# A change to a kernel

A Trainium2 kernel in Tile for eight cores. Each change is traced through the code before it is run; then its result is given, and at the end why.

## The inputs

From the reference program:

~~~python
kernel_name = 'mk_adaln_d1_jaxref_r8_597daf'
~~~

The reference program's inputs, by name, type and shape, before any split over the cores:

~~~text
L0_attn_x: bfloat16 [4, 512, 128]
L0_attn_emb_weight: bfloat16 [32, 16]
L0_attn_qkv_w: bfloat16 [3072, 128]
L0_attn_o_w: bfloat16 [128, 1024]
L0_ffn_router_w: bfloat16 [160, 128]
L0_ffn_expert_bias: bfloat16 [160]
L0_ffn_w_gate: bfloat16 [160, 64, 128]
L0_ffn_w_down: bfloat16 [160, 128, 64]
L0_ffn_w_gate_shared: bfloat16 [64, 128]
L0_ffn_w_down_shared: bfloat16 [128, 64]
L0_c: bfloat16 [4, 128]
L0_wmod: bfloat16 [128, 768]
~~~

## The kernel

This version passes the check below.

~~~python
import numpy as np
import ml_dtypes
from concourse import mybir
import concourse.bass as bass
BF = mybir.dt.bfloat16
F32 = mybir.dt.float32
I32 = mybir.dt.int32
AF = mybir.ActivationFunctionType
OP = mybir.AluOpType
AX = mybir.AxisListType
OKSUM = 128 * 32 + 16 * 512
LOWS = [0, 1, 2, 3, 4, 5, 6, 7, 8, 12, 16, 23, 32, 46, 64, 91]
def input_shard_spec():
    return {
        "L0_attn_x": (("core_a", "core_b"), None, None),
        "L0_c": (("core_a", "core_b"), None),
    }
def _bucket(rel):
    a = abs(rel)
    b = max(k for k in range(16) if LOWS[k] <= a)
    return b + (16 if rel > 0 else 0)
def _bias_select():
    d = np.zeros((2, 32, 512), np.float32)
    for half, s in ((0, 1), (1, -1)):
        far = 31 if s > 0 else 15
        for n in range(511):
            d[half, _bucket(s * (255 - n)), n] += 1.0
            d[half, far, n] -= 1.0
    return d
def kernel(tc, ins, outs):
    nc = tc.nc
    bf16 = ml_dtypes.bfloat16
    eye = np.eye(128, dtype=np.float32)
    c_sel = nc.inline_tensor(_bias_select().astype(bf16), name="c_sel")
    c_perm = nc.inline_tensor(np.stack([np.concatenate([eye[::-1], eye], 1), np.concatenate([eye, eye[::-1]], 1)]).astype(bf16), name="c_perm")
    c_eye = nc.inline_tensor(eye.astype(bf16), name="c_eye")
    c_selx = nc.inline_tensor(np.repeat(eye[0:32, 0:32], 64, axis=1).astype(bf16), name="c_selx")
    c_eye32 = nc.inline_tensor(eye, name="c_eye32")
    x = ins["L0_attn_x"]
    cv = ins["L0_c"]
    wmod = ins["L0_wmod"]
    qkv = ins["L0_attn_qkv_w"]
    o_w = ins["L0_attn_o_w"]
    emb = ins["L0_attn_emb_weight"]
    rw = ins["L0_ffn_router_w"]
    eb = ins["L0_ffn_expert_bias"]
    wg = ins["L0_ffn_w_gate"].rearrange("e i h -> (e i) h")
    wd = ins["L0_ffn_w_down"]
    wgs = ins["L0_ffn_w_gate_shared"]
    wds = ins["L0_ffn_w_down_shared"]
    b_dram = nc.dram_tensor("b_scr", [16, 512], F32)
    e_dram = nc.dram_tensor("e_scr", [16, 512], BF)
    c_dram = [nc.dram_tensor(f"c_scr{t}", [160, 128], BF) for t in range(2)]
    from contextlib import ExitStack
    ET = mybir.EngineType
    with ExitStack() as st:
        cst = st.enter_context(tc.sbuf_pool(name="cst", bufs=1))
        wrk = st.enter_context(tc.sbuf_pool(name="wrk", bufs=3))
        prg = st.enter_context(tc.sbuf_pool(name="prg", bufs=6))
        srg = st.enter_context(tc.sbuf_pool(name="srg", bufs=20))
        big = st.enter_context(tc.psum_pool(name="big", bufs=2))
        st.enter_context(tc.manual_schedule(engines={ET.PE, ET.Activation, ET.DVE, ET.Pool, ET.SP}))
        st_a = ExitStack()
        epl = st_a.enter_context(tc.sbuf_pool(name="epl", bufs=1))
        pp = st.enter_context(tc.psum_pool(name="pp", bufs=1))
        wup = cst.tile([128, 512], BF, name="wup")
        nc.vector.memset(wup[:], 0.0)
        pe_half = nc.tensor.snap(nc.tensor.partition_id() % 2)
        xt = cst.tile([128, 4, 128], BF, name="xt")
        nc.sync.dma_start(out=xt[:], in_=x[0].rearrange("(a p) d -> p a d", p=128))
        cT = cst.tile([128, 1], BF, name="cT")
        nc.scalar.dma_start(out=cT[:], in_=cv.rearrange("o d -> d o"))
        nc.scalar.preload_act_table_set("natural_log_exp_and_others")
        sel = cst.tile([32, 2, 512], BF, name="sel")
        nc.gpsimd.dma_start(out=sel[:], in_=c_sel.rearrange("o p f -> p o f"))
        em = cst.tile([32, 16], BF, name="em")
        nc.gpsimd.dma_start(out=em[:], in_=emb[:, :])
        p_half = nc.gpsimd.snap(nc.gpsimd.partition_id() % 2)
        perm = cst.tile([128, 256], BF, name="perm")
        nc.gpsimd.dma_start(out=perm[:], in_=c_perm[bass.ds(p_half, 1), :, :].rearrange("o p f -> p (o f)"))
        wm = cst.tile([128, 768], BF, name="wm")
        nc.sync.dma_start(out=wm[:], in_=wmod[:, :])
        wq = cst.tile([128, 3072], BF, name="wq")
        for j in range(3):
            nc.sync.dma_start_transpose(out=wq[:, 1024 * j:1024 * j + 1024].unsqueeze(1), in_=qkv[1024 * j:1024 * j + 1024, :])
        wgT = cst.tile([128, 10240], BF, name="wgT")
        wdD = cst.tile([128, 20480], BF, name="wdD")
        owT = cst.tile([128, 8, 128], BF, name="owT")
        rwT = cst.tile([128, 160], BF, name="rwT")
        wgsT = cst.tile([128, 64], BF, name="wgsT")
        xres = cst.tile([128, 2, 128], BF, name="xres")
        def fuse_wd(eng, k):
            o = 1 if k >= 8 else 0
            blk = wdD[64:128, 2048 * k:2048 * k + 2048].rearrange("p (k r) -> p k r", r=256)
            eng.tensor_copy(blk[:, :, o:o + 128], blk[:, :, o + 127:o + 255])
        def wd_ap(p):
            c = 256 * p + (1 if p >= 64 else 0)
            return wdD[:, c:c + 128]
        def warm(pool, tag, n):
            wps = pool.tile([128, 512], F32, name="wps", tag=tag)
            for _ in range(n):
                nc.tensor.matmul(wps[:], lhsT=wup[:, 0:128], rhs=wup[:], start=True, stop=True)
        one_k = cst.tile([1, 128], BF, name="one_k")
        one_c = cst.tile([128, 1], F32, name="one_c")
        madd = cst.tile([128, 4], F32, name="madd")
        V = cst.tile([128, 4, 16, 65], BF, name="V")
        nc.vector.memset(one_k[:], 1.0)
        eps = cst.tile([128, 1], F32, name="eps")
        nc.vector.memset(eps[:], 1e-5)
        nhalf = cst.tile([128, 4], F32, name="nhalf")
        nc.vector.memset(nhalf[:], -0.5)
        nc.vector.memset(one_c[:], 1.0)
        nc.vector.memset(madd[:], 0.0)
        nc.vector.memset(madd[:, 1::2], 1.0)
        nc.vector.memset(V[:, :, :, 64:65], 1.0)
        cex = cst.tile([128, 1], F32, name="cex")
        crec = cst.tile([128, 1], F32, name="crec")
        sc32 = cst.tile([128, 1], F32, name="sc32")
        schl = cst.tile([128, 2], BF, name="schl")
        schl_b = cst.tile([128, 2, 128], BF, name="schl_b")
        modg = cst.tile([128, 2, 128], F32, name="modg")
        gsgn = cst.tile([128, 2, 128], F32, name="gsgn")
        gate = cst.tile([128, 2, 128], F32, name="gate")
        modc = cst.tile([128, 4], F32, name="modc")
        st1 = cst.tile([128, 4, 6], F32, name="st1")
        mv1 = cst.tile([128, 4, 2], F32, name="mv1")
        rs1 = cst.tile([128, 4], F32, name="rs1")
        xn = cst.tile([128, 4, 128], BF, name="xn")
        hT = cst.tile([128, 512], BF, name="hT")
        hTq = cst.tile([128, 256], BF, name="hTq")
        warm(big, "big", 3)
        e_ps = pp.tile([16, 512], F32, name="e_ps", tag="a")
        nc.tensor.matmul(e_ps[:], lhsT=em[:], rhs=sel[:, bass.ds(pe_half, 1), :].rearrange("p o f -> p (o f)"), start=True, stop=True)
        warm(big, "big", 1)
        e_sb = cst.tile([16, 512], BF, name="e_sb")
        nc.scalar.activation(cex[:], cT[:], AF.Exp, scale=-1.0)
        for a in range(4):
            nc.vector.bn_stats(st1[:, a, :], xt[:, a, :])
        for a in range(4):
            nc.vector.bn_aggr(mv1[:, a, :], st1[:, a, :])
        nc.vector.tensor_scalar(cex[:], cex[:], 1.0, None, OP.add)
        nc.vector.reciprocal(crec[:], cex[:])
        nc.vector.tensor_mul(sc32[:], cT[:], crec[:])
        nc.vector.tensor_copy(schl[:, 0:1], sc32[:])
        nc.vector.tensor_sub(schl[:, 1:2], sc32[:], schl[:, 0:1])
        nc.scalar.activation(rs1[:], mv1[:, :, 1], AF.Ln, bias=eps[:])
        nc.scalar.activation(rs1[:], rs1[:], AF.Exp, scale=-0.5)
        nc.scalar.activation(e_sb[:], e_ps[:], AF.Exp)
        nc.gpsimd.dma_start(out=e_dram[:, :], in_=e_sb[:])
        nc.gpsimd.tensor_scalar(schl_b[:], schl[:].unsqueeze(2).to_broadcast([128, 2, 128]), 2.0, None, OP.mult)
        modc_ps = pp.tile([128, 4], F32, name="modc_ps", tag="k")
        for n, j in enumerate((0, 1, 3, 4)):
            for z in range(2):
                nc.tensor.matmul(modc_ps[:, n:n + 1], lhsT=wm[:, 128 * j:128 * j + 128], rhs=schl[:, z:z + 1], start=(z == 0), stop=(z == 1))
        warm(big, "big", 1)
        wps = big.tile([128, 512], F32, name="wps", tag="big")
        nc.tensor.matmul(wps[:, 0:256], lhsT=wup[:, 0:128], rhs=wup[:, 0:256], start=True, stop=True)
        nmr = cst.tile([128, 1], F32, name="nmr")
        nc.vector.tensor_scalar(nmr[:], mv1[:, 3, 0:1], rs1[:, 3:4], -1.0, OP.mult, OP.mult)
        for a in range(3):
            nc.vector.tensor_scalar(xn[:, a, :], xt[:, a, :], mv1[:, a, 0:1], rs1[:, a:a + 1], OP.subtract, OP.mult)
        nc.scalar.activation(xn[:, 3, :], xt[:, 3, :], AF.Identity, scale=rs1[:, 3:4], bias=nmr[:])
        nc.vector.tensor_add(modc[:], modc_ps[:], madd[:])
        hq_ps = pp.tile([128, 256], F32, name="hq_ps", tag="q")
        h_ps = [pp.tile([128, 256], F32, name=f"h_ps{z}", tag="va"[z]) for z in range(2)]
        for a in range(4):
            xa = xn[:, bass.ds(pe_half * (3 - 2 * a) + a, 1), :].rearrange("p o d -> p (o d)")
            if a < 2:
                nc.tensor.matmul(hq_ps[:, 128 * a:128 * a + 128], lhsT=xa, rhs=perm[:, 128:256], start=True, stop=True)
            nc.tensor.matmul(h_ps[a // 2][:, 128 * (a % 2):128 * (a % 2) + 128], lhsT=xa, rhs=perm[:, 0:128], start=True, stop=True)
        warm(big, "big", 1)
        nc.scalar.activation(hTq[:], hq_ps[:], AF.Identity, scale=modc[:, 1:2], bias=modc[:, 0:1])
        for z in range(2):
            nc.vector.tensor_scalar(hT[:, 256 * z:256 * z + 256], h_ps[z][:], modc[:, 1:2], modc[:, 0:1], OP.mult, OP.add)
        idn = cst.tile([128, 128], BF, name="idn")
        nc.sync.dma_start(out=idn[:], in_=c_eye[:, :])
        idn32 = cst.tile([128, 128], F32, name="idn32")
        nc.sync.dma_start(out=idn32[:], in_=c_eye32[:, :])
        ebias = cst.tile([1, 160], BF, name="ebias")
        nc.sync.dma_start(out=ebias[:], in_=eb[:].unsqueeze(0))
        wds_n = cst.tile([128, 64], BF, name="wds_n")
        nc.sync.dma_start(out=wds_n[:], in_=wds[:, :])
        selx = cst.tile([32, 32, 64], BF, name="selx")
        nc.sync.dma_start(out=selx[:].rearrange("p e i -> p (e i)"), in_=c_selx[:, :])
        E = epl.tile([128, 16, 384], BF, name="E")
        base = e_dram[:, :]
        for g in range(4):
            src = bass.AP(base.tensor, 4 * g * 512, [[1, 128], [512, 4], [1, 384]])
            nc.sync.dma_start(out=E[:, 4 * g:4 * g + 4, :], in_=src)
        nc.sync.dma_start_transpose(out=owT[:], in_=o_w[:, :])
        s_half = nc.sync.snap(nc.sync.partition_id() % 2)
        nc.sync.dma_start_transpose(out=rwT[:].unsqueeze(1), in_=rw[:, :])
        nc.sync.dma_start_transpose(out=wgsT[:].unsqueeze(1), in_=wgs[:, :])
        for t in range(2):
            nc.sync.dma_start(out=xres[:, t, :], in_=x[0, bass.ds(s_half * (384 - 256 * t) + 128 * t, 128), :])
        nc.sync.dma_start_transpose(out=wgT[:].unsqueeze(1), in_=wg[:, :])
        wd_flat = wd[:, :, :]
        def load_wd(c, n):
            nc.sync.dma_start_transpose(
                out=wdD[:, c:c + n].unsqueeze(1),
                in_=bass.AP(wd_flat.tensor, 64 * (c - (c == 16384)), [[64, n], [1, 128]]))
        load_wd(0, 8192)
        load_wd(8192, 5120)
        load_wd(13312, 3072)
        QT = cst.tile([128, 8, 256], BF, name="QT")
        KT = cst.tile([128, 8, 512], BF, name="KT")
        aT = cst.tile([128, 8, 2, 128], BF, name="aT")
        rec = cst.tile([128, 8, 2, 2, 1], F32, name="rec")
        Pt, Av, As, Tp, Sp = {}, {}, {}, {}, {}
        ORD = [(1, 0, 2, 3), (2, 1, 0, 3)]
        def evac(eng, out, in_):
            if eng is nc.scalar:
                nc.scalar.activation(out, in_, AF.Copy)
            else:
                eng.tensor_copy(out, in_)
        def proj_q(p, eng=nc.vector):
            q_ps = pp.tile([128, 256], F32, name="q_ps", tag="v" if p == 1 else "q")
            nc.tensor.matmul(q_ps[:], lhsT=wq[:, 128 * p:128 * p + 128], rhs=hTq[:], start=True, stop=True)
            evac(eng, QT[:, p, :], q_ps[:])
        def proj_k(p):
            k_ps = pp.tile([128, 512], F32, name="k_ps", tag="k")
            nc.tensor.matmul(k_ps[:], lhsT=wq[:, 1024 + 128 * p:1024 + 128 * p + 128], rhs=hT[:], start=True, stop=True)
            nc.vector.tensor_copy(KT[:, p, :], k_ps[:])
        def proj_v(a, g, eng, tag="v"):
            v_ps = pp.tile([128, 8, 64], F32, name="v_ps", tag=tag)
            nc.tensor.matmul(v_ps[:], lhsT=hT[:, 128 * a:128 * a + 128], rhs=wq[:, 2048 + 512 * g:2048 + 512 * g + 512], start=True, stop=True)
            pend.append((eng, V[:, a, 8 * g:8 * g + 8, 0:64], v_ps[:]))
        pend = []
        def evac_v():
            while pend:
                evac(*pend.pop(0))
        def scores(i, slots=range(4)):
            t, p = divmod(i, 8)
            if i not in Sp:
                Sp[i] = big.tile([128, 2, 4, 128], F32, name="s_ps", tag="big")
                Pt[i] = prg.tile([128, 2, 4, 128], BF, name="P", tag="p2")
            for s_ in slots:
                ka = ORD[t][s_]
                for h in range(2):
                    nc.tensor.matmul(
                        Sp[i][:, h, s_, :],
                        lhsT=KT[64 * h:64 * h + 64, p, 128 * ka:128 * ka + 128],
                        rhs=QT[64 * h:64 * h + 64, p, 128 * t:128 * t + 128], start=True, stop=True)
        def expo(i, a=0, b=4):
            nc.scalar.activation(Pt[i][:, :, a:b, :], Sp[i][:, :, a:b, :], AF.Exp, scale=0.125)
        def emul(i):
            t, p = divmod(i, 8)
            P = Pt[i]
            Eb = E[:, 2 * p:2 * p + 2, :].rearrange("p h (s q) -> p h s q", q=128)
            if i < 5:
                nc.gpsimd.tensor_mul(P[:, :, 0:2, :], P[:, :, 0:2, :], Eb[:, :, 0:2, :])
            elif t == 0:
                nc.gpsimd.tensor_mul(P[:, :, 0, :], P[:, :, 0, :], Eb[:, :, 0, :])
            else:
                nc.gpsimd.tensor_mul(P[:, :, 0, :], P[:, :, 0, :], Eb[:, :, 0, :])
        def emul_v(i):
            t, p = divmod(i, 8)
            P = Pt[i]
            Eb = E[:, 2 * p:2 * p + 2, :].rearrange("p h (s q) -> p h s q", q=128)
            b = 3 if t else 2
            nc.vector.tensor_mul(P[:, :, 1:b, :], P[:, :, 1:b, :], Eb[:, :, 1:b, :])
        def av_mm(i):
            t, p = divmod(i, 8)
            P = Pt[i]
            avb = pp.tile([128, 512], F32, name="av", tag="v" if i >= 8 and i % 2 else "a")
            av = avb[:, 0:130].rearrange("p (h d) -> p h d", h=2)
            Av[i] = av
            if i >= 5:
                nc.tensor.matmul(avb[:, 256:512], lhsT=wup[:, 0:128], rhs=wup[:, 0:256], start=True, stop=True)
            for h in range(2):
                for n, s_ in enumerate((3, 2, 1, 0)):
                    nc.tensor.matmul(av[:, h, :], lhsT=P[:, h, s_, :], rhs=V[:, ORD[t][s_], 2 * p + h, :], start=(n == 0), stop=(n == 3))
        def norm(i):
            t, p = divmod(i, 8)
            av = Av[i]
            nc.vector.reciprocal(rec[:, p, t], av[:, :, 64:65])
            As[i] = wrk.tile([128, 2, 64], BF, name="a_sb")
            nc.vector.tensor_mul(As[i][:], av[:, :, 0:64], rec[:, p, t].to_broadcast([128, 2, 64]))
        def transp_mm(i, a_sb):
            t_ps = pp.tile([128, 128], F32, name="t_ps", tag="q")
            nc.tensor.matmul(t_ps[:], lhsT=a_sb[:].rearrange("p h d -> p (h d)"), rhs=perm[:, 128:256], start=True, stop=True)
            Tp[i] = t_ps
        def transp_evac(i, eng):
            t, p = divmod(i, 8)
            evac(eng, aT[:, p, t, :], Tp[i][:])
        rga = cst.tile([128, 128], F32, name="rga")
        xdg = cst.tile([128, 2, 128], F32, name="xdg")
        rw32 = cst.tile([128, 160], F32, name="rw32")
        wdsT = cst.tile([64, 128], BF, name="wdsT")
        cntE = cst.tile([16, 1], F32, name="cntE")
        ejk = cst.tile([16, 512], BF, name="ejk")
        lok = cst.tile([128, 32], F32, name="lok")
        cnt = cst.tile([128, 1], F32, name="cnt")
        okf = cst.tile([1, 1], I32, name="okf")
        att, xps, lgp, cbp, acc, Su, Ct = {}, {}, {}, {}, {}, {}, {}
        def gates():
            modg_ps = pp.tile([128, 2, 128], F32, name="modg_ps", tag="a")
            for n, j in enumerate((2, 5)):
                for z in range(2):
                    nc.tensor.matmul(modg_ps[:, n, :], lhsT=schl_b[:, z, :], rhs=wm[:, 128 * j:128 * j + 128], start=(z == 0), stop=(z == 1))
            nc.scalar.activation(modg[:], modg_ps[:], AF.Copy)
        def gate_ops(k, z):
            if z == 0:
                nc.gpsimd.tensor_scalar(gsgn[:, k, :], modg[:, k, :], 0.0, -0.5, OP.is_ge, OP.add)
            if z == 1:
                nc.gpsimd.tensor_mul(gate[:, k, :], modg[:, k, :], gsgn[:, k, :])
            if z == 2:
                nc.gpsimd.tensor_scalar(gate[:, k, :], gate[:, k, :], 0.25, 2.0, OP.max, OP.mult)
            if z == 3:
                nc.gpsimd.tensor_mul(gate[:, k, :], gate[:, k, :], gsgn[:, k, :])
        def aside(i):
            if i in (1, 2, 3):
                gate_ops(0, i - 1)
            if i == 6:
                nc.scalar.activation(rga[:], gate[:, 0, :], AF.Ln, scale=0.25)
                nc.scalar.activation(rga[:], rga[:], AF.Exp, scale=-1.0)
            if i == 7:
                gate_ops(0, 3)
            if i == 8:
                nc.gpsimd.tensor_mul(rga[:], rga[:], gsgn[:, 0, :])
            if i == 9:
                nc.gpsimd.tensor_mul(xdg[:], xres[:], rga[:].unsqueeze(1).to_broadcast([128, 2, 128]))
            if i == 10:
                nc.gpsimd.tensor_copy(rw32[:], rwT[:])
            if i == 8:
                ds_ps = pp.tile([64, 128], BF, name="ds_ps", tag="k")
                nc.tensor.transpose(ds_ps[:], wds_n[:], idn[:])
                nc.vector.tensor_copy(wdsT[:], ds_ps[:])
        x1 = cst.tile([128, 2, 128], F32, name="x1")
        st2 = cst.tile([128, 2, 6], F32, name="st2")
        mv2 = cst.tile([128, 2, 2], F32, name="mv2")
        rs2 = cst.tile([128, 2], F32, name="rs2")
        xn2 = cst.tile([128, 2, 128], F32, name="xn2")
        hhi = cst.tile([128, 2, 128], BF, name="hhi")
        hfu = cst.tile([128, 2, 128], F32, name="hfu")
        prb = cst.tile([128, 2, 160], F32, name="prb")
        prz = cst.tile([128, 2, 160], F32, name="prz")
        msk = prz
        mx8 = cst.tile([128, 2, 8], F32, name="mx8")
        sm = cst.tile([128, 2], F32, name="sm")
        rsm = cst.tile([128, 2], F32, name="rsm")
        cmb = cst.tile([128, 2, 160], BF, name="cmb")
        cbT = cst.tile([128, 2, 128], BF, name="cbT")
        cb0 = cst.tile([32, 2, 128], BF, name="cb0")
        ssh = cst.tile([64, 2, 128], BF, name="ssh")
        xsh = cst.tile([128, 2, 128], F32, name="xsh")
        yt = hfu
        NS = 16
        def ptile(shape, dt, name):
            return pp.tile(shape, dt, name=name, tag="k")
        def oproj(t, ps):
            if t not in att:
                att[t] = pp.tile([128, 128], F32, name=f"att{t}", tag="ka"[t])
            for p in ps:
                nc.tensor.matmul(att[t][:], lhsT=aT[:, p, t, :], rhs=owT[:, p, :], start=(p == 0), stop=False)
            if 7 in ps:
                nc.tensor.matmul(att[t][:], lhsT=idn32[:], rhs=xdg[:, t, :], start=False, stop=True)
        def x1_stage(t):
            nc.vector.tensor_mul(x1[:, t, :], att[t][:], gate[:, 0, :])
            nc.vector.bn_stats(st2[:, t, :], x1[:, t, :])
            nc.vector.bn_aggr(mv2[:, t, :], st2[:, t, :])
        def rstd(t, eng):
            r = rs2[:, t:t + 1]
            if eng is nc.scalar:
                nc.scalar.activation(r, mv2[:, t, 1:2], AF.Ln, bias=eps[:])
                nc.scalar.activation(r, r, AF.Exp, scale=-0.5)
            else:
                nc.gpsimd.tensor_scalar(r, mv2[:, t, 1:2], 1e-5, None, OP.add)
                nc.gpsimd.tensor_tensor(r, r, nhalf[:, 0:1], OP.pow)
        def xn_stage(t):
            nc.vector.tensor_scalar(xn2[:, t, :], x1[:, t, :], mv2[:, t, 0:1], rs2[:, t:t + 1], OP.subtract, OP.mult)
        def x2_mm(t):
            xps[t] = ptile([128, 128], F32, f"x2_ps{t}")
            nc.tensor.transpose(xps[t][:], xn2[:, t, :], idn32[:])
        def x2_evac(t):
            nc.vector.tensor_scalar(hfu[:, t, :], xps[t][:], modc[:, 3:4], modc[:, 2:3], OP.mult, OP.add)
            nc.vector.tensor_copy(hhi[:, t, :], hfu[:, t, :])
        def lg_mm(t):
            lgp[t] = ptile([128, 160], F32, f"lg_ps{t}")
            nc.tensor.matmul(lgp[t][:], lhsT=one_k[:], rhs=ebias[:], start=True, stop=False)
            nc.tensor.matmul(lgp[t][:], lhsT=hfu[:, t, :], rhs=rw32[:], start=False, stop=True)
        def lg_post(t):
            nc.vector.max(mx8[:, t, :], lgp[t][:])
            nc.vector.match_replace(prz[:, t, :], mx8[:, t, :], lgp[t][:], -3.0e38)
        def mask(t):
            nc.vector.tensor_scalar(msk[:, t, :], prz[:, t, :], -2.9e38, None, OP.is_le)
        def probs(t):
            nc.scalar.activation(prb[:, t, :], lgp[t][:], AF.Tanh, scale=0.5)
        def cmb_vec(t):
            nc.vector.scalar_tensor_tensor(cmb[:, t, :], prb[:, t, :], 1.0, msk[:, t, :], OP.add, OP.mult, accum_out=sm[:, t:t + 1])
        def cmb_mm(t):
            cbp[t] = ptile([128, 2, 128], BF, f"cb_ps{t}")
            nc.tensor.transpose(cbp[t][:, 0, :], cmb[:, t, 2 * NS:160], idn[:])
            nc.tensor.transpose(cbp[t][0:32, 1, :], cmb[:, t, 0:2 * NS], idn[:])
        def cb_evac(t, eng=nc.gpsimd):
            nc.vector.tensor_copy(cbT[:, t, :], cbp[t][:, 0, :])
            eng.dma_start(out=bass.AP(c_dram[t][:, :].tensor, 0, [[128, 64], [8192, 2], [1, 128]]), in_=cbT[:, t, :])
            nc.vector.tensor_copy(cb0[:, t, :], cbp[t][0:32, 1, :])
            if t == 1:
                nc.gpsimd.dma_start(out=bass.AP(c_dram[t][:, :].tensor, 128 * 128, [[128, 16], [2048, 2], [1, 128]]), in_=cb0[:, t, :])
        def fetch(t, c):
            C = crg.tile([128, 16, 128], BF, name="C", tag="c4")
            Ct[t, c] = C
            for par in range(2):
                off = par * 8192 + (c - 1) * 2048 if c else 16384 + par * 2048
                src = bass.AP(c_dram[t][:, :].tensor, off, [[0, 64], [128, 16], [1, 128]])
                nc.sync.dma_start(out=C[64 * par:64 * par + 64, :, :], in_=src)
        Ups = {}
        def silu(t, g):
            nc.scalar.activation(Su[t, g][:], Ups[t, g][:], AF.Silu)
        def up(t, g, act=True):
            Su[t, g] = srg.tile([128, 8, 128], BF, name="S", tag="s2")
            u_ps = big.tile([128, 8, 128], F32, name="u_ps", tag="big")
            Ups[t, g] = u_ps
            for j in range(8):
                p = 8 * g + j
                nc.tensor.matmul(u_ps[:, j, :], lhsT=wgT[:, 128 * p:128 * p + 128], rhs=hhi[:, t, :], start=True, stop=True)
            if act:
                silu(t, g)
        csp = {}
        def pick(t, g):
            for z in range(2):
                cs_ps = pp.tile([128, 4, 128], F32, name="cs_ps", tag="qv"[z])
                csp[t, g, z] = cs_ps
                for j in range(4):
                    p = 8 * g + 4 * z + j
                    nc.tensor.matmul(cs_ps[:, j, :], lhsT=selx[:, 2 * p:2 * p + 2, :], rhs=cb0[:, t, :], start=True, stop=True)
        def weigh(t, g, zs=range(2)):
            S = Su[t, g]
            if t == 0 and 8 * g < NS:
                if (t, g, 0) not in csp:
                    pick(t, g)
                for z in zs:
                    cs_ps = csp[t, g, z]
                    nc.vector.tensor_mul(S[:, 4 * z:4 * z + 4, :], S[:, 4 * z:4 * z + 4, :], cs_ps[:])
            else:
                o = 8 * (g % 2)
                nc.vector.tensor_mul(S[:], S[:], Ct[t, g // 2][:, o:o + 8, :])
        def down(t, g):
            if g == 0:
                acc[t] = pp.tile([128, 128], F32, name=f"acc{t}", tag="ak"[t])
            for j in range(8):
                p = 8 * g + j
                nc.tensor.matmul(acc[t][:], lhsT=Su[t, g][:, j, :], rhs=wd_ap(p), start=(p == 0), stop=(p == 79))
        sps = {}
        def shared_up():
            sh_ps = ptile([64, 2, 128], F32, "sh_ps")
            nc.tensor.matmul(sh_ps[:], lhsT=wgsT[:], rhs=hhi[:], start=True, stop=True)
            nc.scalar.activation(ssh[:], sh_ps[:], AF.Silu)
        def shared_down():
            sps[0] = ptile([128, 2, 128], F32, "os_ps")
            for t in range(2):
                nc.tensor.matmul(sps[0][:, t, :], lhsT=ssh[:, t, :], rhs=wdsT[:], start=True, stop=True)
        def shared_add():
            nc.vector.tensor_mul(xsh[:], sps[0][:], gate[:, 1:2, :].to_broadcast([128, 2, 128]))
            nc.gpsimd.tensor_add(xsh[:], xsh[:], x1[:])
            nc.vector.tensor_scalar(rsm[:], sm[:], 2e-9, 0.4, OP.add, OP.mult)
            nc.vector.reciprocal(rsm[:], rsm[:])
        def finish(t):
            nc.vector.scalar_tensor_tensor(yt[:, t, :], acc[t][:], rsm[:, t:t + 1], gate[:, 1, :], OP.mult, OP.mult)
            nc.vector.tensor_add(yn[:, t, :], yt[:, t, :], xsh[:, t, :])
        def interleave(yout):
            for par in range(2):
                z_ps = pp.tile([128, 128], F32, name="z_ps", tag="qv"[par])
                for t in range(2):
                    nc.tensor.matmul(z_ps[64 * t:64 * t + 64, :], lhsT=idn[:, par::2], rhs=yn[:, t, :], start=True, stop=True)
                evac((nc.vector, nc.scalar)[par], yout[:, par, :], z_ps[:])
        def range_check(k):
            if k == 0:
                nc.vector.tensor_scalar(ejk[:], e_sb[:], 1e-10, None, OP.is_ge)
                nc.vector.scalar_tensor_tensor(ejk[:], e_sb[:], 1e10, ejk[:], OP.is_le, OP.mult, accum_out=cntE[:])
                recf = rec[:].rearrange("p a b c o -> p (a b c o)")
                nc.vector.tensor_scalar(lok[:], recf, 1e-30, None, OP.is_ge)
                nc.vector.scalar_tensor_tensor(lok[:], recf, 1e20, lok[:], OP.is_le, OP.mult, accum_out=cnt[:])
            else:
                ok_ps = ptile([1, 1], F32, "ok_ps")
                nc.tensor.matmul(ok_ps[:], lhsT=cnt[:], rhs=one_c[:], start=True, stop=False)
                nc.tensor.matmul(ok_ps[:], lhsT=cntE[:], rhs=one_c[0:16, :], start=False, stop=True)
                nc.vector.tensor_copy(okf[:], ok_ps[:])
        proj_q(0, nc.scalar)
        for z in range(2):
            k_ps = pp.tile([128, 256], F32, name="k_ps", tag="ka"[z])
            nc.tensor.matmul(k_ps[:], lhsT=wq[:, 1024:1152], rhs=hT[:, 256 * z:256 * z + 256], start=True, stop=True)
            nc.vector.tensor_copy(KT[:, 0, 256 * z:256 * z + 256], k_ps[:])
        proj_q(1)
        scores(0)
        expo(0)
        proj_k(1)
        proj_v(0, 0, nc.scalar, "a")
        proj_v(1, 0, nc.scalar)
        evac_v()
        emul(0)
        for i in range(16):
            if i > 0:
                expo(i)
            evac_v()
            if 4 <= i:
                transp_evac(i - 4, nc.vector)
            if i + 1 < 16:
                scores(i + 1)
            if i < 6:
                proj_k(i + 2)
                proj_q(i + 2)
            if i >= 6:
                emul_v(i - 1)
            if i == 14:
                lg_mm(0)
            if i == 11:
                oproj(0, range(8))
                x1_stage(0)
            if i == 0:
                gates()
            if i >= 2:
                av_mm(i - 2)
                if i == 13:
                    x2_mm(0)
                    x2_evac(0)
                if i == 14:
                    lg_post(0)
                    mask(0)
                if i == 15:
                    up(0, 0, False)
                norm(i - 2)
            if i >= 3:
                transp_mm(i - 3, As[i - 3])
            if i < 6:
                proj_v((2, 3, 0, 1, 2, 3)[i], (0, 0, 1, 1, 1, 1)[i], nc.vector if i == 0 else nc.scalar)
            if i > 0:
                emul(i)
            aside(i)
            if i == 12:
                rstd(0, nc.scalar)
                xn_stage(0)
        A, B = 0, 1
        nc.scalar.preload_act_table_set("silu_and_others")
        probs(0)
        silu(A, 0)
        up(A, 1)
        cmb_vec(0)
        transp_evac(12, nc.vector)
        av_mm(14)
        emul_v(15)
        norm(14)
        cmb_mm(0)
        transp_mm(13, As[13])
        for z in range(4):
            gate_ops(1, z)
        cb_evac(0)
        transp_evac(13, nc.vector)
        up(A, 2)
        av_mm(15)
        norm(15)
        transp_mm(14, As[14])
        transp_evac(14, nc.vector)
        fuse_wd(nc.gpsimd, 0)
        up(A, 3)
        transp_mm(15, As[15])
        transp_evac(15, nc.vector)
        oproj(1, range(7))
        range_check(0)
        up(A, 4)
        oproj(1, [7])
        x1_stage(1)
        st_a.close()
        crg = st.enter_context(tc.sbuf_pool(name="crg", bufs=6, reuse_waits="tile"))
        y = cst.tile([128, 2, 128], BF, name="y")
        yn = cst.tile([128, 2, 128], BF, name="yn")
        y2 = cst.tile([128, 2, 128], BF, name="y2")
        rstd(1, nc.gpsimd)
        for k in range(1, 5):
            fuse_wd(nc.gpsimd, k)
        for c in range(1, 5):
            fetch(A, c)
        up(A, 5)
        weigh(A, 0, [0])
        range_check(1)
        xn_stage(1)
        weigh(A, 0, [1])
        up(A, 6)
        up(A, 7)
        x2_mm(1)
        x2_evac(1)
        down(A, 0)
        lg_mm(1)
        probs(1)
        lg_post(1)
        up(A, 8)
        mask(1)
        cmb_vec(1)
        up(A, 9)
        pick(A, 1)
        cmb_mm(1)
        cb_evac(1, nc.sync)
        for k in range(5, 8):
            fuse_wd(nc.gpsimd, k)
        load_wd(16384, 4096)
        for c in range(5):
            fetch(B, c)
        for k in range(8, 10):
            fuse_wd(nc.gpsimd, k)
        ops = {"u": up, "w": weigh, "d": down, "p": pick}
        seq = ("wA1 uB0 s0 wA2 wA3 uB1 dA1 s1 dA2 wA4 uB2 dA3 s2 wA5 uB3 dA4 wA6 uB4 dA5 wA7 uB5 dA6 uB6 dA7 wA8 uB7 wA9 uB8 dA8 wB0 uB9 dB0 wB1 dA9 dB1 "
               "wB2 wB3 dB2 wB4 dB3 wB5 dB4 wB6 dB5 wB7 dB6 wB8 dB7 wB9 dB8 f0 dB9 f1")
        for w in seq.split():
            if w[0] in ops:
                ops[w[0]]("AB".index(w[1]), int(w[2]))
            elif w[0] == "s":
                (shared_up, shared_down, shared_add)[int(w[1])]()
            else:
                finish(int(w[1]))
        interleave(y)
        okv = nc.values_load(okf[0:1, 0:1], min_val=0, max_val=16384)
        with tc.If(okv < OKSUM):
            eb_ps = ptile([16, 512], F32, "eb_ps")
            nc.tensor.matmul(eb_ps[:], lhsT=em[:], rhs=sel[:, bass.ds(pe_half, 1), :].rearrange("p o f -> p (o f)"), start=True, stop=True)
            eb_sb = prg.tile([16, 512], F32, name="eb_sb", tag="p2")
            nc.vector.tensor_copy(eb_sb[:, 0:512], eb_ps[:])
            nc.sync.dma_start(out=b_dram[:, :], in_=eb_sb[:, 0:512])
            bbase = b_dram[:, :]
            for p in range(8):
                a_sb = [wrk.tile([128, 2, 64], BF, name="a_sb") for _ in range(2)]
                for h in range(2):
                    B = prg.tile([128, 512], F32, name="B", tag="p2")
                    nc.sync.dma_start(out=B[:, 0:384], in_=bass.AP(bbase.tensor, (2 * p + h) * 512, [[1, 128], [1, 384]]))
                    for qt in range(2):
                        f_ps = pp.tile([128, 512], F32, name="f_ps", tag="v")
                        nc.tensor.matmul(f_ps[:], lhsT=QT[64 * h:64 * h + 64, p, 128 * qt:128 * qt + 128], rhs=KT[64 * h:64 * h + 64, p, :], start=True, stop=True)
                        sf = prg.tile([128, 512], F32, name="sf", tag="p2")
                        nc.vector.tensor_scalar(sf[:, 0:512], f_ps[:], 0.125, None, OP.mult)
                        for a in range(2 + qt):
                            o = 128 * (1 - a + qt)
                            nc.vector.tensor_add(sf[:, 128 * a:128 * a + 128], sf[:, 128 * a:128 * a + 128], B[:, o:o + 128])
                        mxr = wrk.tile([128, 1], F32, name="mxr")
                        nc.vector.reduce_max(mxr[:], sf[:, 0:512], axis=AX.X)
                        nc.vector.tensor_scalar(mxr[:], mxr[:], -1.0, None, OP.mult)
                        lsum = wrk.tile([128, 1], F32, name="lsum")
                        pf = prg.tile([128, 1024], BF, name="pf", tag="p2")
                        nc.scalar.activation(pf[:, 0:512], sf[:, 0:512], AF.Exp, bias=mxr[:], accum_out=lsum[:])
                        nc.vector.reciprocal(lsum[:], lsum[:])
                        tp_ps = ptile([128, 512], BF, "tp_ps")
                        for a in range(4):
                            nc.tensor.transpose(tp_ps[:, 128 * a:128 * a + 128], pf[:, 128 * a:128 * a + 128], idn[:])
                        nc.vector.tensor_copy(pf[:, 512:1024], tp_ps[:])
                        fo_ps = pp.tile([128, 64], F32, name="fo_ps", tag="a")
                        for a in range(4):
                            nc.tensor.matmul(fo_ps[:], lhsT=pf[:, 512 + 128 * a:640 + 128 * a], rhs=V[:, a, 2 * p + h, 0:64], start=(a == 0), stop=(a == 3))
                        nc.vector.tensor_scalar(a_sb[qt][:, h, :], fo_ps[:], lsum[:], None, OP.mult)
                for qt in range(2):
                    transp_mm(8 * qt + p, a_sb[qt])
                    transp_evac(8 * qt + p, nc.vector)
            att.clear()
            for t in range(2):
                oproj(t, range(8))
                x1_stage(t)
                rstd(t, nc.gpsimd)
                xn_stage(t)
                x2_mm(t)
                x2_evac(t)
                lg_mm(t)
                lg_post(t)
                mask(t)
                probs(t)
                cmb_vec(t)
                cmb_mm(t)
                cb_evac(t)
            shared_up()
            shared_down()
            shared_add()
            for t in range(2):
                for g in range(10):
                    if g % 2 == 0 and (t == 1 or 8 * g >= NS):
                        fetch(t, g // 2)
                    csp.clear()
                    up(t, g)
                    weigh(t, g)
                    down(t, g)
            for t in range(2):
                finish(t)
            interleave(y2)
            nc.gpsimd.tensor_copy(y[:], y2[:])
        every = cst.tile([128, 8, 256], BF, name="every")
        half = [every[64 * t:64 * t + 64] for t in range(2)]
        with tc.collective(replica_groups=[list(range(8))], shared_outs=[every[:]], sems=2) as cc:
            for t in range(2):
                cc.remote_dma_broadcast_einops(half[t], y[64 * t:64 * t + 64].rearrange("p t d -> p (t d)"), remote_sem=cc.sems[t], repeat="R p f -> S p R f")
            for t in range(2):
                cc.wait_inc(cc.sems[t], 16, acquire=[half[t]])
        for t in range(2):
            for k, eng in enumerate((nc.sync, nc.scalar)):
                dst = bass.AP(outs[0][:, :, :].tensor, 128 * (128 * t + k * (384 - 256 * t)), [[256, 64], [512 * 128, 4], [1, 256]])
                eng.dma_start(out=dst, in_=every[64 * t:64 * t + 64, k::2, :])
~~~

## The check

Each version is built for the chip and then run in the instruction-level simulator with its race detector on. The run must end, and the outputs must be finite and agree with the reference within bounds. A version can fail by a data race, a semaphore race, a deadlock, NaN or inf, wrong values, a read of memory that it has not written, or a refusal by the build. The simulator fills memory that was never written with NaN and refuses most reads of bytes that still belong to an earlier tile. Tile gives a tile its slot at its first write; tiles of one tag take their slots in the order in which the code first writes them, while other ready work may be reordered; a deadlock over slots is found when the kernel is built.

## Change 1, to the kernel above

~~~diff
--- before.py
+++ after.py
@@ -498,9 +498,9 @@
                 transp_evac(i - 4, nc.vector)
             if i + 1 < 16:
                 scores(i + 1)
-            if i < 6:
-                proj_k(i + 2)
-                proj_q(i + 2)
+            if i == 0:
+                proj_k(2)
+                proj_q(2)
             if i >= 6:
                 emul_v(i - 1)
             if i == 14:
@@ -521,6 +521,9 @@
                 if i == 15:
                     up(0, 0, False)
                 norm(i - 2)
+            if i < 5:
+                proj_k(i + 3)
+                proj_q(i + 3)
             if i >= 3:
                 transp_mm(i - 3, As[i - 3])
             if i < 6:
~~~

### Trace

1. The diff has two hunks.
   - Hunk 1 replaces `if i < 6: proj_k(i + 2); proj_q(i + 2)` by `if i == 0: proj_k(2); proj_q(2)`. It touches pp tags "k" and "q", and KT and QT.
   - Hunk 2 adds `if i < 5: proj_k(i + 3); proj_q(i + 3)` after `norm(i - 2)` and before `transp_mm(i - 3, ...)`. Tags and buffers are the same.

2. Is every pair index still produced once? Before the loop come `proj_q(0, nc.scalar)`, the z loop for KT[:, 0], `proj_q(1)` and `proj_k(1)`. Trip 0 gives 2 at the top and 3 below; trips 1, 2, 3 and 4 give 4, 5, 6 and 7. The set is 0 to 7 with no repeat, and p = 7 reads wq columns 896:1024 and 1920:2048, inside 3072.

3. Does each `scores(i + 1)` still follow its writers? Trip 0 runs `scores(1)`, written before the loop. Trip 1 runs `scores(2)`, from the top of trip 0. Trip 2 runs `scores(3)`, from the lower part of trip 0. Trip 6 runs `scores(7)`, from trip 4. Trips 7 to 14 run pairs 8 to 15, where `divmod(i, 8)` gives p = 0 to 7 again, all written. The distance is one trip longer than before from index 3 on, so no read comes ahead of its write.

4. Tag "k" has one slot. In trip 0 it is now taken twice: k_ps for 2, then k_ps for 3. `proj_k` issues its `nc.vector.tensor_copy(KT[:, p, :], k_ps[:])` at once, so the copy for 2 stands on the DVE ahead of anything that depends on the matmul for 3. Between the two stands `gates()`, which takes tag "a". The next user of "k" after index 7 is ds_ps in `aside(8)`. Each new matmul waits only on an older copy, so the chain runs one way.

5. Tag "q" is shared with t_ps. Could q_ps land on an unread t_ps? Trip 3: q_ps for 6, its DVE copy, then t_ps of `transp_mm(0)`. Trip 4: `transp_evac(0, nc.vector)` at the top, then q_ps for 7 lower down, its copy, then t_ps of pair 1. Trip 5: `transp_evac(1)`, no q_ps, t_ps of pair 2. First writes and last reads alternate in code order, which settles the slot.

6. Does the new position make a wait cycle between PE and DVE? Trip 2, PE: scores(3), av_mm(0), k 5, q 5, proj_v(0, 1). DVE: reciprocal and multiply of norm(0), copy KT 5, copy QT 5. norm(0) waits for av_mm(0), which PE issues earlier. k 5 waits for the KT 4 copy of trip 1. In trip 3, `transp_mm(0, As[0])` waits for norm(0) of trip 2 and the QT 6 copy; neither depends on a later PE instruction. No loop closes.

7. Tags "a" and "v" meet the moved lines at their neighbours. `proj_v` in trip 0 follows the new k 3 and q 3, and its evacuation is deferred through `pend` to `evac_v()` at the start of trip 1. Its matmul on "v" needs only the earlier evacuation from that tag, placed before the loop. `proj_q` takes "v" only for p == 1, outside the loop. av on "a" in trip 2 follows the modg copy of trip 0 on ScalarE. Nothing is rearranged within either tag.

8. PSUM collisions: the Trainium skill's PSUM page says two engines touching one bank and quadrant at once raise an error. pp has four one-bank tags, and big holds two slots of 4 KiB, making eight banks. At the new place a DVE copy from "k" can overlap a PE write to "q", as it could before: two tiles, two banks. Within one bank, the tile dependency orders matmul before copy, and the slot release orders copy before the next matmul.

9. V readiness for av_mm(0) in trip 2: V blocks 0 and 1 evacuate before the loop, block 2 at the start of trip 1, block 3 at the start of trip 2. All precede `av_mm` in the code, and none was moved.

10. Shapes, dtypes and start/stop flags are untouched; the arithmetic is the same values written earlier or later. SBUF does not grow.

11. Weighing: no fault was found. The riskiest new access is q_ps for 7 in trip 4, on the slot that held t_ps of pair 0; `transp_evac(i - 4, nc.vector)` at the top of that trip frees it. The forecast is a run that ends with correct values.

Verdict before the run: it passes the check (chance of passing: 95 in 100).

### Result

The version passed the check.

## Why change 1 passed

A near version deadlocked:

~~~text
concourse.bass_interp.DeadlockException: Deadlock detected!
Tile q_ps_442 (needed by I-443, InstMatmult from kernel.py::218) is waiting for a slot of tag 'q' of pool 'pp' (bufs=1); all of that tag's slots are held by t_ps_435.
If the tiles on a line above must be live at the same time, raise bufs= for their tag or give some of them another tag.
Core 0, ins I-444, InstTensorCopy from kernel.py::215 deadlocked waiting for instruction I-443, InstMatmult from kernel.py::218 to complete in instruction I-444
Core 0, ins I-449, InstTensorCopy from kernel.py::215 deadlocked waiting for instruction I-444, InstTensorCopy from kernel.py::215 to start in instruction I-449
[cut]
~~~

From that version to this one:

~~~diff
--- before.py
+++ after.py
@@ -522,11 +522,11 @@
                     up(0, 0, False)
                 norm(i - 2)
+            if i < 5:
+                proj_k(i + 3)
+                proj_q(i + 3)
             if i >= 3:
                 transp_mm(i - 3, As[i - 3])
             if i < 6:
                 proj_v((2, 3, 0, 1, 2, 3)[i], (0, 0, 1, 1, 1, 1)[i], nc.vector if i == 0 else nc.scalar)
-            if i < 5:
-                proj_k(i + 3)
-                proj_q(i + 3)
             if i > 0:
                 emul(i)
~~~

The tightest place is tag "q" of pool `pp`, with one slot shared by `q_ps` and `t_ps`. The copy that frees a `t_ps`, `transp_evac(i - 4, nc.vector)`, stands at the top of the next trip, on the same VectorE stream as the `q_ps` evacuation. The kernel's `manual_schedule` includes PE and DVE.

In this version `proj_q(i + 3)` stands before `transp_mm(i - 3, As[i - 3])`. Trip 3: q_ps for index 6, its copy, then t_ps of pair 0. Trip 4: `transp_evac(0)`, q_ps for 7, its copy, t_ps of pair 1. Each holder's reader precedes the next holder's first write.

In the near version the projections followed `transp_mm`. In trip 3 the pair 0 t_ps took the slot, and q_ps for 6 then needed it. The message states three links of the cycle: `q_ps_442` waits while `t_ps_435` holds tag 'q'; I-444, a copy, waits for I-443, the matmul; I-449, also a copy, waits for I-444 to start. Counted on in code order from `t_ps_435`, I-444 is the QT copy for 6 and I-449 is `transp_evac(0, nc.vector)`, queued behind it on VectorE; that copy is the only reader of `t_ps_435`, so it closes the cycle. The rule comes from the message (one slot, `bufs=1`) and from the code's order. The order against `proj_v` does not matter to tag "q", since `proj_v` in the loop uses "v".

The trace in hindsight. Step 5 decided it, by alternating the holders of tag "q" trip by trip; step 6 tested the same PE and DVE order for a cycle and found none. The pass settles, for the simulator, the slot orders of "k", "a" and "v" in steps 4 and 7 and the V readiness in step 9. A chip run of this version is not run.

To carry over. When a PSUM tile's writer and copy move within a software-pipelined loop, list the users of its single-slot tag trip by trip, and check that the previous holder's last read does not stand, in its engine's program order, behind an instruction that waits for the new tile's first write, such as that tile's own evacuation.
